# A change to a kernel

A Trainium2 kernel in raw Bass. Each change is traced through the code before it is run; then its result is given, and at the end why.

## The inputs

The reference program's inputs, by name, type and shape:

~~~text
L0_attn_x: float32 [2, 2048, 256]
L0_attn_W_attn: float32 [256, 768]
L0_attn_b_attn: float32 [768]
L0_attn_W_proj: float32 [256, 256]
L0_attn_b_proj: float32 [256]
L0_attn_omega: float32 [16, 128]
L0_ffn_Wg: float32 [4, 256]
L0_ffn_bg: float32 [4]
L0_ffn_Wi: float32 [1024, 256]
L0_ffn_Wo: float32 [256, 1024]
L0_ffn_A: float32 [4, 4, 256]
L0_ffn_B: float32 [4, 1024, 4]
L0_c: float32 [2, 256]
L0_wmod: float32 [256, 1536]
~~~

## The kernel

This version passes the check below. Parts that the changes do not touch are left out, as marked.

~~~python
from contextlib import ExitStack
import concourse.bass as bass
from concourse import mybir
P = 128
B, SEQ, C = 2, 2048, 256
H, DH, M = 16, 16, 128
F, E, R = 1024, 4, 4
T = 512
NT = T // P
KT = C // P
FT = F // P
NB = B * SEQ // T
BLOCKS_PER_ROW = SEQ // T
# ... lines 14 to 16 left out
VA = P // GROUP
PAIR_ROWS = 2 * DH
XROWS = 3 * PAIR_ROWS + 4
LORA = E * R
LROWS = 96
# ... lines 22 to 32 left out
def qk_columns(j):
    kind, half = j % 2, j // 2
    return slice(kind * C + half * P, kind * C + (half + 1) * P)
# ... lines 36 to 45 left out
        self.sem, self.per = sem, per
    def at(self, n, c):
        return n * self.per + c
def wait(eng, signal, n, c):
    eng.wait_ge(signal.sem, signal.at(n, c))
def build(nc, x, w_attn, b_attn, b_columns, w_proj, b_proj, omega_rows, bg, wi_t, wo_t, low_cols, lora_rows, c_cols, wmod,
          consts, out, parts_out, norms_out):
    ctx = ExitStack()
    with ctx:
        def sb(name, shape, dt=F32):
            return ctx.enter_context(nc.sbuf_tensor(name, shape, dt))
        def sig(name, per=0):
            return Signal(ctx.enter_context(nc.semaphore(name)), per)
# ... lines 59 to 62 left out
            at += width
        ident, causal, headsum, prio, expert = (cols[name] for name in CONSTS)
# ... lines 65 to 71 stand in the diff
        qk_bias = sb("qk_bias", [P, 4])
        v_bias = sb("v_bias", [P, C])
        bg_row = sb("bg_row", [P, E])
        neg_half = sb("neg_half", [P, NT])
# ... lines 76 to 84 stand in the diff
        stats, mv = sb("stats", [P, NT, 6]), sb("mv", [P, NT, 2])
        var_eps, rstd = sb("var_eps", [P, NT]), sb("rstd", [P, NT])
        neg_mean, shift = sb("neg_mean", [P, NT]), sb("shift", [P, NT])
        h_r, h_l = sb("h_r", [P, KT, T], F32R), sb("h_l", [P, KT, T], F32R)
        qk_r, qk_l = sb("qk_r", [P, 4, T], F32R), sb("qk_l", [P, 4, T], F32R)
        norm_r, norm_l = sb("norm_r", [P, T], F32R), sb("norm_l", [P, T], F32R)
# ... lines 91 to 93 left out
        phkT = sb("phkT", [P, 2, 2, T])
# ... lines 95 to 97 left out
        s_sb = sb("s_sb", [P, NT, P])
        oT_sb = s_sb
        state = sb("state", [P, 2, GROUPS, P])
# ... lines 101 to 107 stand in the diff
        wsum, w1 = sb("wsum", [P, NT]), sb("w1", [P, NT])
        pair_q = [phq[:, i // 2, 2 * (i % 2):2 * (i % 2) + 2] for i in range(4)]
        pair_q.append(xr[:].rearrange("p (a t) c -> p a (t c)", a=2))
# ... lines 111 to 117 stand in the diff
        low = am_phk[0:LROWS, 2, 0]
        h_f = am_phk[:, 1, 0:2]
# ... lines 120 to 122 left out
        wa_raw = [flat(phkT[:, k])[:, 0:3 * C] for k in range(KT)]
        wi_raw = [flat(am_phk[:, 2, 2 * k:2 * k + 2]) for k in range(2)]
        wo_raw = [flat(am[:, 2 * h:2 * h + 2]) for h in range(2)]
# ... lines 126 to 131 stand in the diff
        s_rep = tg[:].rearrange("p b n -> p (b n)")[:, 0:KT * B * P].rearrange("p (k b m) -> p k b m", k=KT, b=B)
        def bank(name):
            return ctx.enter_context(nc.psum_tensor(name, [P, 512], F32))
        ring = [bank(f"ring{i}") for i in range(4)]
        pa = [bank("pa0"), bank("pa1")]
# ... lines 137 to 139 left out
        qk_bank = [pa[0], pa[1], ring[2], ring[1]]
        y_bank = [ring[0][:], pb[0]]
        norm_bank = [ring[RING], ring[0]]
        lead_bank = [ring[RING], pa[0], ring[1], ring[2]]
        gate_bank = [pa[1], ring[0]]
        z_bank = [ring[3], ring[1], ring[0], ring[2]]
        score_bank = lambda q, a: (pa if q else pb)[a]
# ... lines 147 to 151 left out
        om_high, om_done = sig("om_high"), sig("om_done")
        set_const, set_silu, set_mod = (sig("set_" + x) for x in ("const", "silu", "mod"))
# ... lines 154 to 160 stand in the diff
        x_loaded, tok_free = sig("x_loaded", 16), sig("tok_free", 1)
        ln1_vec, ln1_pool, hn_ready = sig("ln1_vec", 10), sig("ln1_pool", 2), [sig("hn_vec", 2), sig("hn_act", 2)]
# ... lines 163 to 173 left out
        prod_ps, d_ps = sig("prod_ps", 2 * GROUPS), sig("d_ps", GROUPS)
        copied = [sig("copied0", GROUPS), sig("copied1", GROUPS)]
# ... lines 176 to 183 stand in the diff
        h2_ps = sig("h2_ps", 2)
        h2_full, h2_r, h2_parts = [sig("h2_full0", 1), sig("h2_full1", 1)], sig("h2_r", 2), sig("h2_parts", 2)
# ... lines 186 to 192 left out
        wo_mm, wo_first, fin = sig("wo_mm", FT), sig("wo_first", 1), sig("fin", 2)
        scaled = sig("scaled", NT)
# ... lines 195 to 200 stand in the diff
            return row.rearrange("p (o w) -> p o w", o=1).broadcast_to([P, k, row.shape[1]])
# ... lines 202 to 205 left out
        def _(sp):
            def load(signal, *pairs):
                for dst, src in pairs:
                    sp.dma_start(dst, src, allow_slow_non_contiguous=True).then_inc(signal.sem, 16)
# ... lines 210 to 212 left out
            for b in range(2):
                load(ld_x[b], (tok[:, 2 * b:2 * b + 2, :], x_rows[0, :, 2 * b:2 * b + 2, :]))
# ... lines 215 to 224 left out
            load(ld_wp, (bp_row, row_bc(b_proj, C)), (wp, w_proj.rearrange("(k p) n -> p k n", p=P)),
                 (bg_row[:], row_bc(bg, E)))
            sp.sem_inc(out_done.sem, out_done.per)
            sp.sem_inc(scaled.sem, scaled.per)
            def send(n, j):
                wait(sp, qk_split, n, j + 1)
                for part, src in enumerate((qk_r, qk_l)):
                    sp.dma_start(parts_out[part, j // 2, :, j % 2], src[:, j, :].bitcast(F32)).then_inc(qk_out[j // 2].sem, 16)
            def send_norms(n, half):
                for part, src in enumerate((norm_r, norm_l)):
                    for kind in range(2):
                        row = (2 * half + kind) * VA
                        sp.dma_start(norms_out[half, part, :, :, kind].rearrange("a i t -> (a i) t"),
                                     src[row:row + 2 * GROUP, :].bitcast(F32)).then_inc(norm_out[half].sem, 16)
            def fetch_qk(n, half, pairs, signal):
                wait(sp, qk_out[half], n, qk_out[half].per)
                for copy, part in enumerate((0, 0, 1)):
                    src = parts_out[part, half].rearrange("(i r) k t -> r i (k t)", r=PAIR_ROWS)[:, pairs]
                    sp.dma_start(xq[copy * PAIR_ROWS:(copy + 1) * PAIR_ROWS, half, pairs]
                                 .rearrange("r i k t -> r i (k t)").bitcast(F32), src).then_inc(signal.sem, 16)
            def fetch_norms(n, half, pairs, signal):
                wait(sp, norm_out[half], n, norm_out[half].per)
                src = norms_out[half, :, :, pairs].rearrange("q a i k t -> (q a) (i k t)")
                sp.dma_start(xq[3 * PAIR_ROWS:XROWS, half, pairs].rearrange("r i k t -> r (i k t)").bitcast(F32),
                             src).then_inc(signal.sem, 16)
            one, two = slice(0, 1), slice(1, 2)
            first, second, both = slice(0, 2), slice(2, HALF), slice(0, HALF)
            def first_front():
                send(0, 0)
                send(0, 1)
                wait(sp, norm_split, 0, 1)
# ... lines 256 to 258 left out
                fetch_qk(0, 0, two, lead_moved[1])
# ... lines 260 to 263 left out
                wait(sp, norm_split, 0, 2)
# ... lines 265 to 267 left out
            def next_front(n):
# ... lines 269 to 273 left out
                wait(sp, norm_split, n, 2)
# ... lines 275 to 279 left out
            def load_xr(n):
                wait(sp, read_ps, n, GROUPS - 1)
                sp.dma_start(xr[:], block_rows(x_rows, n)).then_inc(xr_loaded.sem, 16)
            def ffn_stores(n):
                dst = block_rows(out_rows, n)
                for b in range(2):
                    wait(sp, fin, n, b + 1)
                    sp.dma_start(dst[:, 2 * b:2 * b + 2, :],
                                 tg[:, b, :].rearrange("p (t c) -> p t c", t=2)).then_inc(out_done.sem, 16)
            def last_stores(n):
                dst = block_rows(out_rows, n)
                for b in range(2):
                    if b == 0:
                        sp.wait_ge(last_first.sem, 1)
                    else:
                        wait(sp, fin, n, 1)
# ... lines 296 to 302 stand in the diff
                wait(sp, tok_free, i, 1)
                sp.dma_start(tok[:], block_rows(x_rows, i + 1)).then_inc(x_loaded.sem, 16)
# ... lines 305 to 309 left out
            wait(sp, out_done, NB, out_done.per)
        @block.tensor
        def _(pe):
            def split3(dst, w_r, w_l, v_r, v_l, first, last, shared=False):
                pe.matmul(dst, w_r, v_r, start=first, stop=False, skip_group_check=shared)
                pe.matmul(dst, w_l, v_r, start=False, stop=False, skip_group_check=shared)
                return pe.matmul(dst, w_r, v_l, start=False, stop=last, skip_group_check=shared)
            def setup_mods(step):
                pe.wait_ge(ld_mod[step].sem, 16 * KT)
                pe.wait_ge(set_silu.sem, 3)
                for m, which in enumerate((1, 0, 4, 3)):
                    if m // 2 != step:
                        continue
                    for half in range(KT):
                        col = (m * KT + half) * B
                        for k in range(KT):
                            mm = pe.matmul(pa[step][:, col:col + B],
                                      wmod_raw[step][k][:, (which - 2 * step) * C + half * P:][:, 0:P],
# ... lines 328 to 333 left out
            def setup_gate(q):
                for b in range(B):
# ... lines 336 to 358 left out
            def norms(n, half):
                wait(pe, sq_ready, n, 2 * half + 2)
# ... lines 361 to 457 left out
            def attend(n, front_next):
# ... lines 459 to 506 left out
                if not front_next:
                    project(n, 0, 0)
# ... lines 509 to 511 left out
                else:
                    project(n, 1, 0)
                out_transpose(n, GROUPS - 1)
            def y_transpose(n, k):
                wait(pe, y_step, n, 3 * GROUPS * (k + 1) // KT)
                for t in range(NT):
                    mm = pe.transpose(y_bank[k][:, t * P:(t + 1) * P], y[:, t, k * P:(k + 1) * P], ident)
                mm.then_inc(yT_ps.sem, 1)
# ... lines 520 to 536 stand in the diff
                if f >= 4:
                    wait(pe, r2_done, n, f - 3)
# ... lines 539 to 545 left out
            def ffn_head(n, front_next):
                if front_next:
                    wait(pe, qk_split, n + 1, 4)
                for t in range(NT):
# ... lines 550 to 555 left out
                    for k, dst in enumerate((ring[3], ring[1])):
                        mm = pe.transpose(dst[:, t * P:(t + 1) * P], tok[:, t, k * P:(k + 1) * P], ident)
# ... lines 558 to 571 left out
                for t in range(NT):
                    mm = pe.transpose(pa[0][:, t * E:(t + 1) * E], lg[rows, t * P:(t + 1) * P], ident[rows, rows])
# ... lines 574 to 592 left out
            def late_output(n, k):
                out_of = lambda t: pa[t // 2][:, t % 2 * C:(t % 2 + 1) * C]
                wait(pe, g_high, n, k + 1)
                for t in range(NT):
                    for w in (wo_r, wo_l):
                        pe.matmul(out_of(t), g_r[:, k % 3, t * P:(t + 1) * P], w[:, k, :], start=False, stop=False,
                                  skip_group_check=True)
# ... lines 600 to 606 left out
            def experts(n, front_next):
# ... lines 608 to 610 left out
                for f in range(FT + 3):
# ... lines 612 to 621 left out
                    if 1 <= f <= FT:
                        wait(pe, r1_done, n, f)
                        w = slice((f - 1) * P, f * P)
                        pe.matmul(z_bank[(f - 1) % 4][:], lora_d[:, w], low_both, start=False, stop=True,
                                  skip_group_check=True).then_inc(z2_ps.sem, 1)
# ... lines 627 to 634 left out
                    if f >= 3:
# ... lines 636 to 643 left out
                        for t in range(NT):
                            tt = slice(t * P, (t + 1) * P)
                            mm = split3(pa[t // 2][:, t % 2 * C:(t % 2 + 1) * C], g_r[:, k % 3, tt], g_l[:, k % 3, tt],
# ... lines 647 to 676 left out
            wait(pe, norm_split, 0, 2)
            setup_gate(1)
# ... lines 679 to 684 stand in the diff
                    y_transpose(n, 0)
                    qk(n + 1, 3, [0])
# ... lines 687 to 704 left out
        def _(act):
            def setup():
# ... lines 707 to 715 left out
                for k in range(KT):
                    act.activation(wa_r[:, k, qk], wa_raw[k][:, qk], ACT.Copy, scale=Q_SCALE).then_inc(wa_high.sem, 1)
            def setup_values():
                v = slice(2 * C, 3 * C)
                for k in range(KT):
                    act.activation(wa_r[:, k, v], wa_raw[k][:, v], ACT.Copy).then_inc(wa_high.sem, 1)
            def setup_bias():
                act.wait_ge(ld_qkb.sem, 16)
                act.activation(qk_bias[:], qk_bias[:], ACT.Copy, scale=Q_SCALE).then_inc(set_act.sem, 1)
            def setup_gate(q):
                act.wait_ge(gates_ps.sem, q + 1)
                act.activation((ga_rows, gb_rows)[q], gate_bank[q][:].rearrange("p (b c) -> p b c", b=B),
                               ACT.Copy).then_inc(gates_sb.sem, 1)
            def normalize_rest(n):
                wait(act, ln1_pool, n, 2)
                for t in range(2, NT):
                    act.activation(tok[:, t, :], tok[:, t, :], ACT.Identity, bias=shift[:, t:t + 1],
                                   scale=rstd[:, t:t + 1]).then_inc(hn_ready[1].sem, 1)
            def front_hT(n):
                wait(act, mod1_set, n, 1)
# ... lines 736 to 740 left out
            def front_qk(n, j):
                wait(act, qk_ps, n, j + 1)
                col = j % 2 * 2 + j // 2
                act.activation(qk_r[:, j, :], qk_bank[j][:], ACT.Identity, bias=qk_bias[:, col:col + 1])
                act.activation(qk_sq[:, j, :], qk_bank[j][:], ACT.Square,
                               bias=qk_bias[:, col:col + 1]).then_inc(sq_ready.sem, 1)
            def front_norm(n, half):
                wait(act, norm_mm, n, half + 1)
                rows = slice(2 * half * VA, 2 * (half + 1) * VA)
                act.activation(norm_r[rows], norm_bank[half][rows], ACT.Copy).then_inc(norm_full.sem, 1)
            def front_norms(n):
                wait(act, norm_mm, n, 2)
                act.activation(norm_r[:], norm_bank[1][:], ACT.Copy).then_inc(norm_full.sem, 2)
            def setup_wi():
                act.wait_ge(ld_wi.sem, 16 * KT)
                for k in range(KT):
                    act.activation(wi_r[:, k, :], wi_raw[k], ACT.Copy).then_inc(late_act.sem, 1)
# ... lines 758 to 763 stand in the diff
            def features(n, q, tiles, lead=False):
                for k in tiles:
# ... lines 766 to 769 left out
                    if k >= 4:
# ... lines 771 to 773 left out
                        src = bank_of[:].rearrange("p (c a m) -> p c a m", c=2, a=2)
                    else:
                        dst = (query(q)[:, k // 2, :], phkT[:, q % 2, k // 2, :])[k % 2]
                        src = bank_of[:]
                    act.activation(dst, src, ACT.Exp).then_inc(exp_done.sem, 1)
            def attend(n, front_next):
                def copy(gr):
# ... lines 781 to 783 left out
                    act.activation(prod_sb[:, 0:2].rearrange("p c k m -> p (c k m)"), pb[0],
                                   ACT.Copy).then_inc(copied[0].sem, 1)
                features(n, 2, range(TILES))
                features(n, 3, range(RUN))
                copy(0)
                features(n, 3, range(RUN, TILES))
                act.wait_ge(wp_done.sem, B)
                features(n, 4, range(TILES))
                for gr in range(1, GROUPS):
                    copy(gr)
                    if gr == GROUPS - 1 and not front_next:
# ... lines 795 to 804 left out
                                front_hT(n + 1)
# ... lines 806 to 812 stand in the diff
                    act.activation(tok[:, t, :], xr[:, t, :], ACT.Identity, bias=shift[:, t:t + 1],
                                   scale=rstd[:, t:t + 1]).then_inc(h2n_first.sem, 1)
                wait(act, ln2_pool, n, 4)
                act.activation(tok[:, 3, :], xr[:, 3, :], ACT.Identity, bias=shift[:, 3:4],
                               scale=rstd[:, 3:4]).then_inc(h2n_act.sem, 1)
                wait(act, mod2c_set, n, 2)
# ... lines 819 to 821 left out
                for k in range(KT):
                    wait(act, h2_full[k], n, 1)
                    act.activation(h_r[:, k, :], h_f[:, k, :], ACT.Copy).then_inc(h2_r.sem, 1)
# ... lines 825 to 827 left out
                act.activation(lg, ring[2][:], ACT.Copy).then_inc(lg_done.sem, 1)
                act.activation(low.bitcast(F32R), ring[2][0:LROWS, :], ACT.Copy).then_inc(low_high.sem, 1)
# ... lines 830 to 832 left out
                for f in range(FT + 3):
# ... lines 834 to 838 left out
                    if f == 0:
                        wait(act, rho_ps, n, 1)
                        act.activation(rho, pa[1][:], ACT.Copy).then_inc(rho_done.sem, 1)
# ... lines 842 to 845 left out
                    if 1 <= f <= FT:
# ... lines 847 to 853 left out
                        act.activation(g_r[:, k % 3, :], g[:, k % 4, :], ACT.Copy).then_inc(g_high.sem, 1)
# ... lines 855 to 870 left out
            features(0, 0, range(TILES), lead=True)
# ... lines 872 to 877 stand in the diff
                    front_qk(n + 1, 1)
# ... lines 879 to 889 left out
        def _(dve):
# ... lines 891 to 901 left out
            def setup_silu():
# ... lines 903 to 905 left out
                step(dve.tensor_scalar(ex[:, 0, 0:KT * B], s_col, 1.0, None, ALU.add))
                step(dve.reciprocal(exo[:, 0, 0:KT * B], ex[:, 0, 0:KT * B]))
                step(dve.tensor_tensor(s_col, c_col, exo[:, 0, 0:KT * B], ALU.mult))
# ... lines 909 to 911 left out
            def setup_mods(step):
                dve.wait_ge(mods_ps.sem, step + 1)
                mods = pa[step][:, 0:8 * B].rearrange("p (m b) -> p b m", b=B)[:, :, 4 * step:4 * step + 4]
                dst = (mod1, mod2)[step][:, :, (0, 2 * C)[step]:]
                mod_step(dve.tensor_scalar(dst[:, :, 0:KT], mods[:, :, 0:KT], 1.0, None, ALU.add))
                mod_step(dve.tensor_copy(dst[:, :, KT:2 * KT], mods[:, :, KT:2 * KT]))
                if step == 0:
                    dve.tensor_copy(mod1_now[:], mod1[:, 0, :]).then_inc(mod1_set.sem, 1)
            def setup_omega():
# ... lines 921 to 924 left out
                dve.tensor_tensor(omega_x[low, :], om_f[low, :], omega_x[low, :].bitcast(F32),
                                  ALU.subtract).then_inc(om_done.sem, 1)
            def setup_wa(cols):
                for k in range(KT):
                    dve.wait_ge(wa_high.sem, (k if cols == 0 else KT + k) + 1)
                    w = slice(0, 2 * C) if cols == 0 else slice(2 * C, 3 * C)
                    if cols == 0:
                        dve.scalar_tensor_tensor(wa_l[:, k, w], wa_raw[k][:, w], Q_SCALE, wa_r[:, k, w].bitcast(F32),
                                                 ALU.mult, ALU.subtract).then_inc(wa_low.sem, 1)
# ... lines 934 to 943 stand in the diff
            def prepare_rstd(n, vec):
                wait(dve, vec, n, 2 * NT)
                dve.tensor_scalar(var_eps[:], mv[:, :, 1], EPS_LN, None, ALU.add).then_inc(vec.sem, 1)
                dve.tensor_scalar(neg_mean[:], mv[:, :, 0], -1.0, None, ALU.mult).then_inc(vec.sem, 1)
            def normalize_apply(n, src, pool, ready):
                wait(dve, pool, n, 1)
                for t in range(NT // 2):
                    dve.tensor_scalar(tok[:, t, :], src[:, t, :], mv[:, t, 0:1], rstd[:, t:t + 1],
                                      ALU.subtract, ALU.mult).then_inc(ready.sem, 1)
            def ln1_stats(n, tiles=range(NT), first=False):
                if not first:
                    wait(dve, x_loaded, n - 1, 16)
                for t in tiles:
                    if first and t % 2 == 0:
                        dve.wait_ge(ld_x[t // 2].sem, 16)
                    dve.bn_stats(stats[:, t, :], tok[:, t, :]).then_inc(ln1_vec.sem, 1)
            def ln1_close(n, first=False):
                wait(dve, ln1_vec, n, NT)
                if not first:
                    dve.tensor_copy(mod1_now[:], row_of(mod1, n)).then_inc(mod1_set.sem, 1)
                aggregate(n, ln1_vec)
                prepare_rstd(n, ln1_vec)
            def h2_copy(n):
                wait(dve, h2_ps, n, 2)
                dve.tensor_scalar(h_f[:, 1, :], ring[1][:], mod2_cols[:, 1:2], mod2_cols[:, KT + 1:KT + 2],
                                  ALU.mult, ALU.add).then_inc(h2_full[1].sem, 1)
            def split_h(n, rounded, per, parts, ks=range(KT)):
                for k in ks:
                    wait(dve, rounded, n, per * (k + 1))
                    dve.tensor_tensor(h_l[:, k, :], h_f[:, k, :], h_r[:, k, :].bitcast(F32),
                                      ALU.subtract).then_inc(parts.sem, 1)
            def split_qk(n, j):
                wait(dve, sq_ready, n, j + 1)
                col = j % 2 * 2 + j // 2
                dve.scalar_tensor_tensor(qk_l[:, j, :], qk_bank[j][:], qk_bias[:, col:col + 1],
                                         qk_r[:, j, :].bitcast(F32), ALU.add, ALU.subtract).then_inc(qk_split.sem, 1)
            def split_norm(n, half):
                wait(dve, norm_full, n, half + 1)
                rows = slice(2 * half * VA, 2 * (half + 1) * VA)
                dve.tensor_tensor(norm_l[rows], norm_bank[half][rows], norm_r[rows].bitcast(F32),
                                  ALU.subtract).then_inc(norm_split.sem, 1)
            def split_norms(n):
                wait(dve, norm_full, n, 2)
                dve.tensor_tensor(norm_l[:], norm_bank[1][:], norm_r[:].bitcast(F32),
                                  ALU.subtract).then_inc(norm_split.sem, 2)
            def values(n, halves=range(2)):
                for b in halves:
                    wait(dve, v_ps, n, b + 1)
                    dve.tensor_tensor(v_ones[:, 2 * b:2 * b + 2, :, 0:DH],
                                      pb[b].rearrange("p (t h d) -> p t h d", t=2, d=DH),
                                      over_tiles(v_bias[:], 2).rearrange("p t (h d) -> p t h d", d=DH),
                                      ALU.add).then_inc(v_done.sem, 1)
# ... lines 996 to 1004 left out
            def setup_wo(h):
# ... lines 1006 to 1008 left out
                dve.tensor_tensor(wo_l[:, four, :].rearrange("p t c -> p (t c)"), wo_raw[h],
                                  high.bitcast(F32), ALU.subtract).then_inc(late_vec.sem, 1)
            def causal_scores(n, q, a):
                wait(dve, a_ps, n, 2 * q + a + 1)
                dve.tensor_tensor(am[:, 2 * (q % 2) + a, :].rearrange("p (c t) -> p c t", c=NT),
                                  score_bank(q, a)[:].rearrange("p (c t) -> p c t", c=NT),
                                  over_tiles(causal, NT), ALU.min).then_inc(am_done.sem, 1)
            def advance_state(n, gr):
                fresh = (n % BLOCKS_PER_ROW + BLOCKS_PER_ROW - 1) // BLOCKS_PER_ROW
                start = state[:, fresh, gr, :] if isinstance(n, int) else \
                    state[:, bass.ds(fresh, 1), gr, :].rearrange("p o m -> p (o m)")
                c0 = (NT + 1) * gr
                wait(dve, d_ps, n, gr + 1)
                dve.tensor_copy(s_sb[:, 0, :], start).then_inc(s_step.sem, 1)
                for c in range(NT):
                    wait(dve, s_step, n, c0 + c + 1)
                    after = s_sb[:, c + 1, :] if c + 1 < NT else state[:, 1, gr, :]
                    dve.tensor_tensor(after, s_sb[:, c, :], turn[:, c, :], ALU.add).then_inc(s_step.sem, 1)
            def add_reads(n, gr):
                wait(dve, read_ps, n, gr + 1)
                dve.tensor_tensor(oT_sb[:], prod_sb[:, :, 0, :], turn, ALU.add).then_inc(oT_added.sem, 1)
            def divide(n, gr):
# ... lines 1031 to 1035 left out
                dve.tensor_scalar(den[:], o[:, :, :, DH], EPS_DEN, None, ALU.add).then_inc(y_step.sem, 1)
                wait(dve, y_step, n, 3 * gr + 1)
                dve.reciprocal(rden[:], den[:]).then_inc(y_step.sem, 1)
                wait(dve, y_step, n, 3 * gr + 2)
                dve.tensor_tensor(y[:, :, gr * GROUP * DH:(gr + 1) * GROUP * DH]
# ... lines 1041 to 1046 stand in the diff
                    if gr:
                        wait(dve, oT_added, n, gr)
# ... lines 1049 to 1059 left out
                for gr in range(1, GROUPS):
# ... lines 1061 to 1070 left out
                    if more:
# ... lines 1072 to 1074 left out
                        if front_next and gr == 2:
                            normalize_apply(n + 1, tok, ln1_pool, hn_ready[0])
                        causal_scores(n, q, 1)
                    elif front_next:
                        split_h(n + 1, hT_r, 2, hT_parts, [1])
                    advance_state(n, gr)
                    if more:
                        causal_scores(n, q + 1, 0)
                        if front_next and gr == 1:
                            ln1_stats(n + 1, [2])
                        causal_scores(n, q + 1, 1)
                    elif front_next:
                        split_qk(n + 1, 0)
# ... lines 1088 to 1093 stand in the diff
                for b in range(2):
                    wait(dve, prj_ps, n, b + 1)
                    two = xr[:, 2 * b:2 * b + 2, :].rearrange("p t c -> p (t c)")
                    dve.tensor_tensor(two, pa[b][:], two, ALU.add).then_inc(x2_step.sem, 1)
                    wait(dve, x2_step, n, b + 1)
                    for t in (2 * b, 2 * b + 1):
                        dve.bn_stats(stats[:, t, :], xr[:, t, :]).then_inc(ln2_vec.sem, 1)
                    wait(dve, ln2_vec, n, 6 * b + 2)
                    w = slice(b * KT, (b + 1) * KT)
                    dve.tensor_copy(mod2_cols[:, w], row_of(mod2, n)[:, 2 * C:][:, w]).then_inc(mod2c_set.sem, 1)
# ... lines 1104 to 1106 left out
                    dve.tensor_scalar(var_eps[:, pair], mv[:, pair, 1], EPS_LN, None, ALU.add).then_inc(ln2_vec.sem, 1)
                    dve.tensor_scalar(neg_mean[:, pair], mv[:, pair, 0], -1.0, None, ALU.mult).then_inc(ln2_vec.sem, 1)
            def normalize_third(n):
                wait(dve, ln2_pool, n, 3)
                dve.tensor_scalar(tok[:, 2, :], xr[:, 2, :], mv[:, 2, 0:1], rstd[:, 2:3],
                                  ALU.subtract, ALU.mult).then_inc(h2n_vec.sem, 1)
            def router(n):
# ... lines 1114 to 1123 left out
                link(dve.tensor_tensor(logit, pa[0][:, 0:NT * E].rearrange("p (t e) -> p t e", e=E),
                                       over_tiles(bg_row[:], NT), ALU.add))
# ... lines 1126 to 1148 left out
                for half, one in enumerate((one1, diff)):
                    for q in range(3):
                        col = 32 * q + LORA * half
                        link(dve.tensor_copy(mk[:, :, col:col + LORA].rearrange("p t (e r) -> p t e r", r=R),
                                             one.rearrange("p t (e o) -> p t e o", o=1)
                                             .broadcast_to([P, NT, E, R])))
            def ratio(n):
# ... lines 1156 to 1158 left out
                dve.tensor_reduce(wsum[:], exo[:, :, 0:E], AX.X, ALU.add).then_inc(rt.sem, 1)
            def mask_low(n, front_next):
# ... lines 1161 to 1165 left out
                dve.tensor_tensor(low_both, low, pa[1][0:LROWS], ALU.mult).then_inc(low_masked.sem, 1)
            def experts(n, front_next):
                wait(dve, rho_done, n, 1)
                late = FT if front_next else FT - 1
                for f in range(FT + 1):
# ... lines 1171 to 1176 left out
                    if f < FT:
                        wait(dve, r2_done, n, f + 1)
                        dve.tensor_tensor(g[:, f % 4, :], g[:, f % 4, :], r2[:, f % 2, :],
                                          ALU.add).then_inc(g_sum.sem, 1)
                    if f == late:
                        low_gated(n, f - 1)
            def low_gated(n, k):
                wait(dve, g_high, n, k + 1)
# ... lines 1185 to 1190 stand in the diff
                    else:
# ... lines 1192 to 1198 stand in the diff
                    wait(dve, scaled, n + 1, 2 * b + 2)
                    dve.tensor_tensor(tg[:, b, :], tg[:, b, :],
                                      xr[:, 2 * b:2 * b + 2, :].rearrange("p t c -> p (t c)"),
                                      ALU.add).then_inc(fin.sem, 1)
            def ffn_rest(n, front_next):
# ... lines 1204 to 1206 left out
                dve.tensor_tensor(low[64:96, :].bitcast(F32R), lg[64:96], low[64:96, :], ALU.subtract).then_inc(low_split.sem, 1)
# ... lines 1208 to 1210 left out
                dve.reciprocal(w1[:], wsum[:]).then_inc(rt.sem, 1)
# ... lines 1212 to 1217 left out
            normalize_apply(0, tok, ln1_pool, hn_ready[0])
# ... lines 1219 to 1234 left out
            setup_lora()
# ... lines 1236 to 1241 stand in the diff
                    split_qk(n + 1, 3)
# ... lines 1243 to 1257 left out
        def _(pool):
            def lora_by_expert():
                pool.wait_ge(late_vec.sem, LATE)
                pool.tensor_scalar(lora_d[:], lora_w[:].bitcast(F32), expert[0:LROWS, 1:2], None,
                                   ALU.mult).then_inc(lora_parts.sem, 1)
                pool.wait_ge(lora_parts.sem, 1)
                pool.tensor_scalar(lora_w[:], lora_w[:].bitcast(F32), expert[0:LROWS, 0:1], None,
                                   ALU.mult).then_inc(lora_parts.sem, 1)
            def gate(q, rows):
                pool.wait_ge(gates_sb.sem, q + 1)
                pool.tensor_scalar(half_sign, rows, 0.0, 0.5, ALU.is_ge, ALU.subtract).then_inc(set_gate.sem, 1)
                pool.wait_ge(set_gate.sem, 4 * q + 1)
                pool.tensor_tensor(rows, rows, half_sign, ALU.mult).then_inc(set_gate.sem, 1)
                pool.wait_ge(set_gate.sem, 4 * q + 2)
                pool.tensor_scalar(rows, rows, 0.125, 4.0, ALU.max, ALU.mult).then_inc(set_gate.sem, 1)
                pool.wait_ge(set_gate.sem, 4 * q + 3)
                pool.tensor_tensor(rows, rows, half_sign, ALU.mult).then_inc(set_gate.sem, 1)
                pool.wait_ge(set_gate.sem, 4 * q + 4)
            def gate_bias():
                pool.wait_ge(ld_wp.sem, 16 * 3)
                pool.tensor_tensor(mod2[:, :, C:2 * C], ga_rows, over_tiles(bp_row, B), ALU.mult)\
                    .then_inc(bias_gated.sem, 1)
# ... lines 1280 to 1286 stand in the diff
                pool.tensor_tensor(rstd[:], var_eps[:], neg_half[:], ALU.pow).then_inc(sem.sem, 1)
# ... lines 1288 to 1290 left out
            def rstd_by_halves(n):
                for b in range(2):
# ... lines 1293 to 1295 left out
                    wait(pool, ln2_vec, n, 6 * b + 6)
# ... lines 1297 to 1320 stand in the diff
                attend(i, True)
# ... lines 1322 to 1328 left out
            pool.tensor_tensor(tg[:, 0, :], tg[:, 0, :], xr[:, 0:2, :].rearrange("p t c -> p (t c)"),
                               ALU.add).then_inc(last_first.sem, 1)
# ... lines 1331 to 1369 left out
def kernel(**inputs):
# ... lines 1371 to 1382 left out
    parts_out = nc.dram_tensor("qk_parts", (2, 2, P, 2, T), F32, kind="Internal").ap()
    norms_out = nc.dram_tensor("norm_parts", (2, 2, 2, HALF, 2, T), F32, kind="Internal").ap()
# ... lines 1385 to 1387 left out
~~~

## The check

Each version is built for the chip and then run in the instruction-level simulator with its race detector on. The run must end, and the outputs must be finite and agree with the reference within bounds. A version can fail by a data race, a semaphore race, a deadlock, NaN or inf, wrong values, a read of memory that it has not written, or a refusal by the build. The simulator fills memory that was never written with NaN and refuses most reads of bytes that still belong to an earlier tile.

## Change 1, to the kernel above

~~~diff
--- before.py
+++ after.py
@@ -65,7 +65,7 @@
         wa_r, wa_l = sb("wa_r", [P, KT, 3 * C], F32R), sb("wa_l", [P, KT, 3 * C], F32R)
         wi_r, wi_l = sb("wi_r", [P, KT, F], F32R), sb("wi_l", [P, KT, F], F32R)
         wo_r, wo_l = sb("wo_r", [P, FT, C], F32R), sb("wo_l", [P, FT, C], F32R)
-        wp_ga = sb("wp_ga", [P, B, KT, C])
+        wp_r, wp_l = sb("wp_r", [P, B, KT, C], F32R), sb("wp_l", [P, B, KT, C], F32R)
         low_t = sb("low_t", [P, KT, P])
         lora_w, lora_d = sb("lora_w", [LROWS, F], F32R), sb("lora_d", [LROWS, F], F32R)
         omega_x = sb("omega_x", [XROWS, 2 * M], F32R)
@@ -76,9 +76,7 @@
         mod1 = sb("mod1", [P, B, 2 * KT])
         mod2 = sb("mod2", [P, B, 2 * C + 2 * KT])
         mod1_now = sb("mod1_now", [P, 2 * KT])
-        mod2_now = sb("mod2_now", [P, 2 * C])
         mod2_cols = sb("mod2_cols", [P, 2 * KT])
-        gb_now, bpg_now = (mod2_now[:, k * C:(k + 1) * C] for k in range(2))
         cT, sT = sb("cT", [P, KT, B]), sb("sT", [P, KT, B])
         tok = sb("tok", [P, NT, C])
         xr = sb("xr", [P, NT, C])
@@ -101,7 +99,7 @@
         den, rden = sb("den", [P, NT, GROUP]), sb("rden", [P, NT, GROUP])
         tg = sb("tg", [P, 2, 2 * C])
         low_both = norm_r[0:LROWS]
-        mk = sb("mk", [P, NT, LROWS])
+        mk = s_sb[:, :, 0:LROWS]
         route = sb("route", [P, 8, NT, E])
         rmax = sb("rmax", [P, 4, NT])
         ex, exo = sb("ex", [P, NT, E + 1]), sb("exo", [P, NT, E + 1])
@@ -111,7 +109,7 @@
         query = lambda q: pair_q[q % len(pair_q)]
         qk_sq = phq[:, 0]
         g, rho = phq[:, 1], am[:, 3]
-        yT = phkT[:, 0]
+        yT_r, yT_l = (norm_r, norm_l), (qk_l[:, 3], qk_r[:, 3])
         y = tg[:].rearrange("p b (t c) -> p (b t) c", t=2)
         g_r, g_l = qk_r[:, 0:3], qk_l[:, 0:3]
         r2, lg = am[:, 0:2], am[:, 2]
@@ -126,6 +124,7 @@
         om_f = am_phk[0:XROWS, 1, 3, 0:2 * M]
         bp_row = tg[:, 1, C:2 * C]
         half_sign = tok[:, 0:B]
+        wp_gated = tok[:].rearrange("p (b k) c -> p b k c", b=B)
         ga_rows, wp = xr[:, 0:B], xr[:, B:B + KT]
         gb_rows = mod2[:, :, 0:C]
         lora_raw = prod_sb[0:LROWS].rearrange("p c k m -> p (c k m)")
@@ -154,7 +153,7 @@
         wa_high, wa_low = sig("wa_high"), sig("wa_low")
         gates_sb, set_gate = sig("gates_sb"), sig("set_gate")
         set_act, mods_ps, gates_ps = sig("set_act"), sig("mods_ps"), sig("gates_ps")
-        wp_done = sig("wp_done")
+        wp_done, wp_high, wp_low = sig("wp_done"), sig("wp_high"), sig("wp_low")
         bias_gated = sig("bias_gated")
         late_vec, late_act = sig("late_vec"), sig("late_act")
         wo_high = sig("wo_high")
@@ -176,8 +175,8 @@
         s_step, read_ps = sig("s_step", (NT + 1) * GROUPS), sig("read_ps", GROUPS)
         oT_added, o_ps, y_step = sig("oT_added", GROUPS), sig("o_ps", GROUPS), sig("y_step", 3 * GROUPS)
         last_first = sig("last_first")
-        mod2_set, mod1_set, mod2c_set = sig("mod2_set", 1), sig("mod1_set", 1), sig("mod2c_set", 2)
-        yT_ps, yT_done, prj_ps = sig("yT_ps", 2), sig("yT_done", 2), sig("prj_ps", 2)
+        mod1_set, mod2c_set = sig("mod1_set", 1), sig("mod2c_set", 2)
+        yT_ps, yT_high, yT_low, prj_ps = sig("yT_ps", 2), sig("yT_high", 2), sig("yT_low", 2), sig("prj_ps", 2)
         xr_loaded, xr_biased, x2_step = sig("xr_loaded", 16), sig("xr_biased", 1), sig("x2_step", 2)
         ln2_vec, ln2_pool = sig("ln2_vec", 12), sig("ln2_pool", 4)
         h2n_first, h2n_vec, h2n_act = sig("h2n_first", 2), sig("h2n_vec", 1), sig("h2n_act", 1)
@@ -195,6 +194,10 @@
         out_done = sig("out_done", 32)
         x_rows = x.rearrange("b (n t p) c -> (b n) p t c", p=P, t=NT)
         out_rows = out.rearrange("b (n t p) c -> (b n) p t c", p=P, t=NT)
+        def row_of(mod, n):
+            row = n // BLOCKS_PER_ROW
+            return mod[:, row, :] if isinstance(n, int) else \
+                mod[:, bass.ds(row, 1), :].rearrange("p o c -> p (o c)")
         def block_rows(rows, n):
             return rows[n] if isinstance(n, int) else rows[bass.ds(n, 1)].rearrange("o p t c -> p (o t) c")
         def over_tiles(row, k):
@@ -296,7 +299,7 @@
                     sp.dma_start(dst[:, 2 * b:2 * b + 2, :],
                                  tg[:, b, :].rearrange("p (t c) -> p t c", t=2)).then_inc(out_done.sem, 16)
             first_front()
-            sp.wait_ge(wp_done.sem, B)
+            sp.wait_ge(wp_low.sem, 1)
             sp.wait_ge(set_gate.sem, 8)
             sp.sem_inc(tok_free.sem, 1)
             with sp.Fori(0, NB - 1) as i:
@@ -520,17 +523,26 @@
             def projection(n, front_next):
                 if front_next:
                     wait(pe, qk_split, n + 1, 2)
-                for half in range(2):
-                    for k in range(KT) if front_next else (1,):
-                        project(n, half, k)
+                if front_next:
+                    project(n, 0, 0)
+                    project(n, 1, 0)
+                project(n, 0, 1)
+                project(n, 1, 1)
             def project(n, half, k):
                 row = n // BLOCKS_PER_ROW
-                wait(pe, yT_done, n, k + 1)
-                w = wp_ga[:, row, k, :] if isinstance(n, int) else \
-                    wp_ga[:, bass.ds(row, 1), k, :].rearrange("p o c -> p (o c)")
-                for t in (2 * half, 2 * half + 1):
-                    mm = pe.matmul(pa[half][:, t % 2 * C:(t % 2 + 1) * C], yT[:, k, t * P:(t + 1) * P], w,
-                                   start=k == 0 and t % 2 == 0, stop=k == KT - 1, skip_group_check=True)
+                w_r, w_l = (w[:, row, k, :] if isinstance(n, int) else
+                            w[:, bass.ds(row, 1), k, :].rearrange("p o c -> p (o c)") for w in (wp_r, wp_l))
+                tiles = (2 * half, 2 * half + 1)
+                out_of = lambda t: pa[half][:, t % 2 * C:(t % 2 + 1) * C]
+                wait(pe, yT_high, n, k + 1)
+                for t in tiles:
+                    for w in (w_r, w_l):
+                        pe.matmul(out_of(t), yT_r[k][:, t * P:(t + 1) * P], w,
+                                  start=k == 0 and t % 2 == 0 and w is w_r, stop=False, skip_group_check=True)
+                wait(pe, yT_low, n, k + 1)
+                for t in tiles:
+                    mm = pe.matmul(out_of(t), yT_l[k][:, t * P:(t + 1) * P], w_r,
+                                   start=False, stop=k == KT - 1, skip_group_check=True)
                 if k == KT - 1:
                     mm.then_inc(prj_ps.sem, 1)
             def base(n, f, first=0, last=3 * KT):
@@ -679,6 +691,7 @@
             features(0, 1, range(RUN, TILES), lead=True)
             pe.wait_ge(set_mod.sem, 4)
             pe.wait_ge(gates_sb.sem, 2)
+            pe.wait_ge(wp_low.sem, 1)
             pe.wait_ge(ld_low.sem, 16)
             def after_attend(n, front_next):
                 if front_next:
@@ -758,6 +771,9 @@
             def setup_wo(h):
                 act.activation(wo_r[:, 4 * h:4 * h + 4, :].rearrange("p t c -> p (t c)"), wo_raw[h], ACT.Copy)\
                    .then_inc(wo_high.sem, 1)
+            def setup_wp():
+                act.wait_ge(wp_done.sem, B)
+                act.activation(wp_r[:], wp_gated, ACT.Copy).then_inc(wp_high.sem, 1)
             def setup_lora():
                 act.wait_ge(ld_lora.sem, 16)
                 act.activation(lora_w[:], lora_raw, ACT.Copy).then_inc(late_act.sem, 1)
@@ -806,7 +822,7 @@
             def y_copy(n, ks):
                 for k in ks:
                     wait(act, yT_ps, n, k + 1)
-                    act.activation(yT[:, k, :], y_bank[k], ACT.Copy).then_inc(yT_done.sem, 1)
+                    act.activation(yT_r[k][:], y_bank[k], ACT.Copy).then_inc(yT_high.sem, 1)
             def ffn(n, front_next):
                 wait(act, ln2_pool, n, 2)
                 for t in range(2):
@@ -872,6 +888,7 @@
             features(0, 1, range(RUN), lead=True)
             setup_gate(1)
             features(0, 1, range(RUN, TILES), lead=True)
+            setup_wp()
             def after_attend(n, front_next):
                 if front_next:
                     front_qk(n + 1, 0)
@@ -934,10 +951,6 @@
                     else:
                         dve.tensor_tensor(wa_l[:, k, w], wa_raw[k][:, w], wa_r[:, k, w].bitcast(F32),
                                           ALU.subtract).then_inc(wa_low.sem, 1)
-            def row_of(mod, n):
-                row = n // BLOCKS_PER_ROW
-                return mod[:, row, :] if isinstance(n, int) else \
-                    mod[:, bass.ds(row, 1), :].rearrange("p o c -> p (o c)")
             def aggregate(n, vec, tiles=range(NT)):
                 for t in tiles:
                     dve.bn_aggr(mv[:, t, :], stats[:, t, :]).then_inc(vec.sem, 1)
@@ -1041,6 +1054,9 @@
                                   .rearrange("p c (j d) -> p c j d", j=GROUP), o[:, :, :, 0:DH],
                                   rden[:].rearrange("p c (j o) -> p c j o", o=1).broadcast_to([P, NT, GROUP, DH]),
                                   ALU.mult).then_inc(y_step.sem, 1)
+            def split_y(n, k):
+                wait(dve, yT_high, n, k + 1)
+                dve.tensor_tensor(yT_l[k], y_bank[k], yT_r[k][:].bitcast(F32), ALU.subtract).then_inc(yT_low.sem, 1)
             def attend(n, front_next):
                 def copy(gr):
                     wait(dve, prod_ps, n, 2 * gr + 2)
@@ -1088,6 +1104,8 @@
                 add_reads(n, GROUPS - 1)
                 if front_next:
                     split_qk(n + 1, 1)
+                else:
+                    split_y(n, 0)
                 divide(n, GROUPS - 1)
             def residual(n):
                 wait(dve, xr_biased, n, 1)
@@ -1185,6 +1203,8 @@
                 dve.tensor_tensor(g_l[:, k % 3, :], g[:, k % 4, :], g_r[:, k % 3, :].bitcast(F32),
                                   ALU.subtract).then_inc(g_low.sem, 1)
             def finish(n, front_next):
+                gate = row_of(mod2, n)[:, 0:C]
+                dve.wait_ge(set_gate.sem, 8)
                 for b in range(2):
                     if b == 0:
                         wait(dve, wo_first, n, 1)
@@ -1192,7 +1212,7 @@
                         wait(dve, wo_mm, n, FT)
                     for t in (2 * b, 2 * b + 1):
                         dve.scalar_tensor_tensor(tg[:, t // 2, t % 2 * C:(t % 2 + 1) * C],
-                                                 pa[t // 2][:, t % 2 * C:(t % 2 + 1) * C], w1[:, t:t + 1], gb_now,
+                                                 pa[t // 2][:, t % 2 * C:(t % 2 + 1) * C], w1[:, t:t + 1], gate,
                                                  ALU.mult, ALU.mult).then_inc(scaled.sem, 1)
                     if b == 0 and not front_next:
                         continue
@@ -1236,6 +1256,9 @@
             setup_mods(1)
             def after_attend(n, front_next):
                 if front_next:
+                    split_y(n, 0)
+                split_y(n, 1)
+                if front_next:
                     split_qk(n + 1, 2)
                 residual(n)
                 if front_next:
@@ -1280,7 +1303,7 @@
                 pool.wait_ge(bias_gated.sem, 1)
             def gate_projection():
                 for row in range(B):
-                    pool.tensor_tensor(wp_ga[:, row], wp, over_tiles(ga_rows[:, row], KT),
+                    pool.tensor_tensor(wp_gated[:, row], wp, over_tiles(ga_rows[:, row], KT),
                                        ALU.mult).then_inc(wp_done.sem, 1)
             def rstd_of(n, vec, sem):
                 wait(pool, vec, n, 2 * NT + 1)
@@ -1297,24 +1320,23 @@
                     wait(pool, ln2_pool, n, 2 * b + 1)
                     pool.tensor_tensor(shift[:, pair], neg_mean[:, pair], rstd[:, pair], ALU.mult).then_inc(ln2_pool.sem, 1)
             def attend(n, front_next):
-                row = n // BLOCKS_PER_ROW
-                src = mod2[:, row, 0:2 * C] if isinstance(n, int) else \
-                    mod2[:, bass.ds(row, 1), 0:2 * C].rearrange("p o c -> p (o c)")
-                pool.tensor_copy(mod2_now[:], src).then_inc(mod2_set.sem, 1)
                 if front_next:
                     rstd_of(n + 1, ln1_vec, ln1_pool)
             def residual(n):
                 wait(pool, xr_loaded, n, 16)
-                wait(pool, mod2_set, n, 1)
                 wait(pool, y_step, n, 3 * GROUPS)
                 two = xr[:]
-                pool.tensor_tensor(two, two, over_tiles(bpg_now, NT), ALU.add).then_inc(xr_biased.sem, 1)
+                pool.tensor_tensor(two, two, over_tiles(row_of(mod2, n)[:, C:2 * C], NT), ALU.add).then_inc(xr_biased.sem, 1)
+            def split_projection():
+                pool.wait_ge(wp_high.sem, 1)
+                pool.tensor_tensor(wp_l[:], wp_gated, wp_r[:].bitcast(F32), ALU.subtract).then_inc(wp_low.sem, 1)
             pool.wait_ge(set_const.sem, 1)
             rstd_of(0, ln1_vec, ln1_pool)
             gate(0, ga_rows)
             gate_bias()
             gate_projection()
             gate(1, gb_rows)
+            split_projection()
             lora_by_expert()
             pool.wait_ge(set_mod.sem, 4)
             with pool.Fori(0, NB - 1) as i:
~~~

### Trace

1. Hunks in order.
- `wp_ga` is replaced by `wp_r`, `wp_l` (F32R, [P,2,2,256]).
- `mod2_now`, `gb_now`, `bpg_now` go.
- `mk` becomes a view of `s_sb`.
- `yT` becomes `yT_r` (over `norm_r`, `norm_l`) and `yT_l` (over `qk_l[:, 3]`, `qk_r[:, 3]`).
- New view `wp_gated` over all of `tok`.
- Semaphores: `wp_high`, `wp_low`, `yT_high`, `yT_low` arrive; `mod2_set`, `yT_done` go.
- `row_of` moves outward.
- SP waits `wp_low` ahead of `tok_free`.
- PE: `project` does three products per tile, `projection` is reordered, and there is a `wp_low` wait.
- ACT: `setup_wp`; `y_copy` writes `yT_r`.
- DVE: `split_y`, called in `attend` or `after_attend`; `finish` reads `mod2` with a `set_gate` wait.
- Pool: `gate_projection` writes `wp_gated`; `split_projection` is added; `attend` loses its copy; `residual` reads `mod2`.

2. Space. Out: `wp_ga` 4096 B, `mod2_now` 2048 B, `mk` 4·96·4 = 1536 B. In: 8192 B. Net growth is 512 B per partition, small; the total cannot be formed from the printed lines.

3. `mk` over `s_sb`. Does it lose data? `router` writes columns 32q + 16·half, 16 wide, for q 0..2, which fills all 96. The last `s_sb` content is `oT_sb` of group 3, and the divide for that group follows its transposes. The next overwrite is `advance_state(n+1, 0)`, behind `wait(dve, d_ps, n, gr + 1)`. PE raises that after the earlier mask transposes, and matmuls complete in program order by the Trainium skill's TensorE page. The visible lines order it.

4. `yT_r`, `yT_l` operands. `dve.tensor_tensor(yT_l[k], y_bank[k], yT_r[k][:].bitcast(F32), ...)` has one PSUM and one SBUF input, both [P,512], which satisfies the PSUM page's one-PSUM-input limit. For n+1, `qk_r[:, 3]` is written by `front_qk(n+1, 3)`, whose PE product follows y work in `after_attend`; those lines are partly left out, so its ordering against `project(n, *, 1)` is not settled here.

5. `project` flags. For half 0: t=0, `w_r`, k=0 has start; the rest are False. t=1 finds clear bits in its columns of the bank and overwrites, then accumulates. `w is w_r` compares within the loop variable `w`; `w_r` keeps its object, so start fires once. The comprehension's own `w` does not leak. Sound.

6. `wp_gated`, the setup path. `wp_gated = tok[:].rearrange("p (b k) c -> p b k c", b=B)`: row b=0 is `tok[:, 0:2]`, row 1 is `tok[:, 2:4]`. The unchanged neighbour is `half_sign = tok[:, 0:B]`, with B=2: again `tok[:, 0:2]`, 2·256·4 = 2048 B from the start of `tok`. So `half_sign` and `wp_gated[:, 0]` are the same bytes. Are their lives disjoint?

7. Pool order at setup: `gate(0, ga_rows)`, `gate_bias()`, `gate_projection()`, `gate(1, gb_rows)`, `split_projection()`. `gate(0)` is finished with `half_sign` when it waits `set_gate` 4. `gate_projection` then writes rows 0 and 1 and raises `wp_done` to 2. Next `gate(1)` waits `gates_sb` ≥ 2 and executes `pool.tensor_scalar(half_sign, rows, 0.0, 0.5, ALU.is_ge, ALU.subtract)`, which stores ±0.5 over `wp_gated[:, 0]`.

8. The reader on ACT: `setup_gate(1)` (raises `gates_sb` to 2), `features(0, 1, range(RUN, TILES), lead=True)`, then `setup_wp`: `act.wait_ge(wp_done.sem, B)` and `act.activation(wp_r[:], wp_gated, ACT.Copy)`. Does anything hold Pool's `half_sign` store until after that copy? `gate(1)` waits only `gates_sb`, and the increment to 2 is issued on ACT before `setup_wp`. Does anything hold the copy until after `gate(1)`? `wp_done` = 2 was raised before `gate(1)`. `set_gate` reaches 8 only at the end of `gate(1)`, and the visible ACT lines never wait on it. The feature waits in between are left out, but the printed feature work concerns PE products, not Pool's gate. So the ACT read and the Pool write of `tok[:, 0:2]` have no order between them.

9. Even if the schedule fixed an order, Pool writes before `split_projection` reads `wp_gated`. That read waits `wp_high`, after the clobber in Pool's own order. With Pool first, `wp_r[:, 0]` is the ±0.5 pattern and every block of sequence 0 is projected with wrong weights. With ACT first, `wp_l[:, 0]` is ±0.5 minus the good weight. Values are finite and wrong either way.

10. The other users of `tok`: SP waits `wp_low` ≥ 1 and `set_gate` ≥ 8 before `tok_free`, so the x load of block 1 comes after the split. That closes the reload side only, not the `half_sign` overlap.

11. Removed `mod2_set`: `finish` waits `set_gate` 8 for `gb_rows`. `residual` reads `mod2[:, C:2C]`, written by Pool itself in `gate_bias`, which waits `bias_gated` afterwards. Both are covered.

12. Last block. DVE runs `add_reads(n, GROUPS - 1)`, which waits `read_ps`, then `split_y(n, 0)`. PE runs `project(n, 0, 0)`, which now waits `yT_low`, and then three lines left out, before `project(n, 1, 0)`. If the last group's read sits in those lines, the two would wait on each other. The deciding lines are not printed, and this would be met only in the last block.

13. Weighing. The overlap of steps 6 to 8 occurs in setup, before any loop: Pool's store into `half_sign` against ACT's read of `wp_gated`, with no semaphore between them. The race detector should meet it first. The wrong values of step 9 are its consequence, and the possible stall of step 12 comes much later. The forecast is a data race.

Verdict before the run: it fails with a data race (chance of passing: 4 in 100).

### Result

The version failed with a data race.

~~~text
RaceCondition: Single-core race (core 0)
WRITE(tok) without proper synchronization with prior op READ(tok) which is Activation instruction #46, but this WRITE is only synchronized with Activation instructions through #42.
Prior Instruction I-2032 : ACT Activation wait:S[wp_done]>=2 out=[dt.float32r@wp_r_set:[[1024, 128], [1, 1024]]] in=[dt.float32@tok_set:[[1024, 128], [1, 1024]], 0, 1, 0] func=ActivationFunctionType.Copy  update:S[wp_high]++1
Current Instruction I-3460 :  PL TensorScalarPtr wait:S[gates_sb]>=2 out=[dt.float32@tok_set:[[1024, 128], [1, 512]]] in=[dt.float32@mod2_set:[[1032, 128], [516, 2], [1, 256]], 0, 0.5] op0=AluOpType.is_ge reverse0=False op1=AluOpType.subtract reverse1=False apply_transpose=False is_tensor_scalar_addr=False is_scalar_tensor_tensor=False is_tensor_tensor_scan=False negate_second_output=False  update:S[set_gate]++1
~~~

## Trying a fix

Steps 6 to 8 found it: I-3460 is the `half_sign` store of `gate(1)`, I-2032 the `setup_wp` read of `tok`. A repair must finish both `wp_gated` readers first. The likely stall of step 12 is mended too, by running `split_y` before the last `add_reads`.

~~~diff
--- before.py
+++ after.py
@@ -1102,9 +1102,9 @@
                     elif front_next:
                         split_qk(n + 1, 0)
+                if not front_next:
+                    split_y(n, 0)
                 add_reads(n, GROUPS - 1)
                 if front_next:
                     split_qk(n + 1, 1)
-                else:
-                    split_y(n, 0)
                 divide(n, GROUPS - 1)
             def residual(n):
@@ -1336,6 +1336,7 @@
             gate_bias()
             gate_projection()
+            split_projection()
+            pool.wait_ge(wp_low.sem, 1)
             gate(1, gb_rows)
-            split_projection()
             lora_by_expert()
             pool.wait_ge(set_mod.sem, 4)
~~~

`wp_high` orders the activation copy before the Pool split, and `wp_low` orders the split before `half_sign` is stored again, so both readers see the weights. SP still waits for `set_gate` 8. The new risk is a left-out setup wait on the second gate before `setup_wp`, which would stall. The early `split_y` needs only `yT_high`, which should not depend on the last read. Left-out uses of the aliased `yT` and `mk` storage remain a risk, but a pass is more likely. Chance of passing: 66 in 100.

The patched version passed the check.

The pass confirms a cure: both reads of `wp_gated` now precede `gate(1)`'s store. The patched version was not run on a chip. It gives up the second gate's overlap with those reads. "A repair must finish both `wp_gated` readers first" is too strong: scratch outside `tok`, in free bytes, would also do. The early `split_y` guessed at left-out PE lines; no run tested either hunk, or the `wp_low` wait, alone.

## Why change 1 failed

Two names for the same bytes need an order between the last reader of one and the next writer of the other. A count raised before that read, here `gates_sb`, cannot give it. The order must come from the reader's own completion, or from something that is itself ordered after it, as `wp_low` is ordered after the activation copy in the patch.

Before the change `gate_projection` wrote `wp_ga`, a buffer of its own, so overwriting `tok` was harmless.

A chip would be harmed: in program order `gate(1)` spoils row 0 before `split_projection` reads it (not run).

The trace in hindsight. The forecast was right, and steps 6 to 8 decided it.

Step 3's "The visible lines order it" is too strong: the mask transposes and the raise of `d_ps` are in left-out lines. Step 4 rightly left the reuse of `qk_r[:, 3]` open for want of its lines. Step 12 was a doubt resting on unprinted PE lines, and the result does not settle it. The patched version moves `split_y(n, 0)` ahead of the last `add_reads`, so the feared `read_ps` wait no longer precedes `yT_low` there. Whether the last block would have stalled without that move was not run.

To carry over. When a change places a longer-lived buffer over an existing one, list every other alias of those bytes, including small scratch views in unchanged code, and check that each later scratch write is ordered after every reader, on any engine, of the new buffer's data.
